# A change to a kernel

A Trainium2 kernel in Tile. Each change is traced through the code before it is run; then its result is given, and at the end why.

## The inputs

From the reference program:

~~~python
kernel_name = 'mk_recurrent_d2_jaxref_r8_93f330'
~~~

The reference program's inputs, by name, type and shape:

~~~text
L0_attn_x: float32 [32, 256, 128]
L0_attn_ln1_g: float32 [2, 128]
L0_attn_ln1_b: float32 [2, 128]
L0_attn_ln2_g: float32 [2, 128]
L0_attn_ln2_b: float32 [2, 128]
L0_attn_wq: float32 [2, 128, 128]
L0_attn_bq: float32 [2, 128]
L0_attn_wk: float32 [2, 128, 128]
L0_attn_bk: float32 [2, 128]
L0_attn_wv: float32 [2, 128, 128]
L0_attn_bv: float32 [2, 128]
L0_attn_wo: float32 [2, 128, 128]
L0_attn_w1: float32 [2, 128, 512]
L0_attn_b1: float32 [2, 512]
L0_attn_w2: float32 [2, 512, 128]
L0_ffn_router_w: float32 [64, 128]
L0_ffn_w_gate: float32 [64, 128, 96]
L0_ffn_w_up: float32 [64, 128, 96]
L0_ffn_w_down: float32 [64, 96, 128]
L0_ffn_ws_gate_up: float32 [128, 192]
L0_ffn_ws_down: float32 [96, 128]
L1_attn_Wq: float32 [128, 128]
L1_attn_bq: float32 [128]
L1_attn_Wk: float32 [2, 128, 128]
L1_attn_bk: float32 [2, 128]
L1_attn_Wv: float32 [2, 128, 128]
L1_attn_bv: float32 [2, 128]
L1_attn_Wo: float32 [128, 128]
L1_attn_bo: float32 [128]
L1_attn_ln_g: float32 [128]
L1_attn_ln_b: float32 [128]
L1_ffn_gate_w: float32 [128, 32]
L1_ffn_shared_gate_w: float32 [128, 256]
L1_ffn_shared_up_w: float32 [128, 256]
L1_ffn_shared_down_w: float32 [256, 128]
L1_ffn_routed_gate_w: float32 [32, 128, 256]
L1_ffn_routed_up_w: float32 [32, 128, 256]
L1_ffn_routed_down_w: float32 [32, 256, 128]
~~~

## The kernel

This version passes the check below. Parts that the changes do not touch are left out, as marked.

~~~python
from contextlib import ExitStack
import concourse.bass as bass
import concourse.tile as tile
from concourse import mybir
from concourse._compat import with_exitstack
F32 = mybir.dt.float32
I32 = mybir.dt.int32
U32 = mybir.dt.uint32
AF = mybir.ActivationFunctionType
ALU = mybir.AluOpType
AX = mybir.AxisListType
PSUM = bass.MemoryType.PSUM
DRAM = bass.MemoryType.DRAM
P = 128
BATCH, SEQ, D = 32, 256, 128
T = BATCH * SEQ
NT = T // P
GT = 4
NG = NT // GT
GW = GT * P
LAYERS, HEADS, DPH, FF0 = 2, 2, 64, 512
E0, K0, C0, F0 = 64, 8, 64, 96
E1, F1 = 32, 256
H1, D1, O1 = 16, 8, 2
S1 = 96
EPS = 1e-5
HALF = T // 2
CONSTS = {"ident": P, "tri": P, "bmask": P, "bones": H1, "rotq": SEQ, "rotk": SEQ}
SMALL0 = {
    "attn": LAYERS * 4 * D, "w1": LAYERS * FF0, "w2": LAYERS * FF0, "g1": LAYERS, "b1": LAYERS,
    "g2": LAYERS, "b2": LAYERS, "bq": LAYERS, "bk": LAYERS, "bv": LAYERS, "fb": LAYERS * 4,
    "router": E0, "sgu": 2 * F0,
}
SMALL1 = {
    "wq": D, "wkv": 4 * D, "wo": D, "bq": 1, "lg": 1, "lb": 1, "router": E1,
    "sg": F1, "su": F1, "sd": F1,
}
def columns(sizes):
    at, out = 0, {}
    for name, n in sizes.items():
        out[name] = (at, at + n)
        at += n
    return out, at
@with_exitstack
def recurrent_kernel(ctx: ExitStack, tc: tile.TileContext, x, consts, small0, wsd, wgu, wd, small1, bias1, wr, out):
    nc = tc.nc
    vec, act, pool, pe, sp = nc.vector, nc.scalar, nc.gpsimd, nc.tensor, nc.sync
    def bcast(ap, axis, n):
        ap = ap.unsqueeze(axis)
        return ap.broadcast_to([n if i == axis else s for i, s in enumerate(ap.shape)])
    keep = ctx.enter_context(tc.tile_pool(name="keep", bufs=1))
    dram = ctx.enter_context(tc.tile_pool(name="dram", bufs=1, space=DRAM))
    psum = ctx.enter_context(tc.tile_pool(name="psum", bufs=4, space=PSUM))
    def bank(tag="mm", bufs=2):
        return psum.tile([P, GW], F32, tag=tag, name=f"ps_{tag}", bufs=bufs)
    tab0 = dram.tile([T + P, D + E0], F32, name="tab0")
    moe0 = dram.tile([T + P, D], F32, name="moe0")
    xslot = dram.tile([S1 * P, D], F32, name="xslot")
    yslot = dram.tile([S1 * P, D], F32, name="yslot")
    def rows(ap, g):
        return ap[g * GW : (g + 1) * GW].rearrange("(t p) d -> p t d", p=P)
    s_all = keep.tile([P, NT, D], F32, name="s_all")
    cc, n_cc = columns(CONSTS)
    con = keep.tile([P, n_cc], F32, name="con")
    sp.dma_start(con, consts)
    def const(name):
        return con[:, cc[name][0] : cc[name][1]]
    ident = const("ident")
    zero = keep.tile([P, GW], F32, name="zero")
    pool.memset(zero, 0.0)
    half = keep.tile([P, 1], F32, name="half")
    vec.memset(half, 0.5)
    power = keep.tile([P, GT], F32, name="power")
    vec.memset(power, -0.5)
    flat = xslot.rearrange("(p a b) d -> p a (b d)", p=P, b=GW // D)
    sp.dma_start(flat, bcast(zero, 1, S1 * D // GW))
    sp.dma_start(tab0[T:], zero[:, : D + E0])
    sp.dma_start(moe0[T:], zero[:, :D])
    def normed(wk, src, dst):
        st = wk.tile([P, GT, 6], F32, name="bn_st")
        mv = wk.tile([P, GT, 2], F32, name="bn_mv", bufs=3)
        rs = wk.tile([P, 2, GT], F32, name="bn_rs", bufs=3)
        for j in range(GT):
            vec.bn_stats(st[:, j], src[:, j])
            vec.bn_aggr(mv[:, j], st[:, j])
        pool.tensor_scalar(rs[:, 0], mv[:, :, 1], 1.0, EPS, ALU.mult, ALU.add)
        pool.tensor_tensor(rs[:, 0], rs[:, 0], power, ALU.pow)
        pool.tensor_scalar(rs[:, 1], mv[:, :, 0], -1.0, 0.0, ALU.mult, ALU.add)
        for j in range(GT):
            pool.tensor_scalar(dst[:, j], src[:, j], rs[:, 1, j : j + 1], rs[:, 0, j : j + 1], ALU.add, ALU.mult)
    def transposed(src):
        ps = bank("tr", 2)
        for j in range(GT):
            pe.transpose(ps[:, j * P : (j + 1) * P], src[:, j], ident)
        return ps
    with ExitStack() as c0:
        w0 = c0.enter_context(tc.tile_pool(name="w0", bufs=1))
        wk = c0.enter_context(tc.tile_pool(name="wk0", bufs=2))
        s0, n_s0 = columns(SMALL0)
        sw = w0.tile([P, n_s0], F32, name="sw0")
        sp.dma_start(sw, small0)
        sd = w0.tile([F0, D], F32, name="sd0")
        sp.dma_start(sd, wsd)
        def par(name, at=0, n=None):
            a, b = s0[name]
            return sw[:, a + at : b if n is None else a + at + n]
        key = w0.tile([P, HALF], F32, name="key")
        fold = w0.tile([P, LAYERS, 7], F32, name="fold")
        for l in range(LAYERS):
            ps = bank()
            for i in range(7):
                w = par("attn", (4 * l + i) * D, D) if i < 3 else par("w1", l * FF0 + (i - 3) * P, P)
                pe.matmul(ps[:, i : i + 1], w, par(("b1", "b2")[i >= 3], l, 1), start=True, stop=True)
            for i, name in enumerate(("bq", "bk", "bv")):
                vec.tensor_tensor(fold[:, l, i : i + 1], ps[:, i : i + 1], par(name, l, 1), ALU.add)
            vec.tensor_tensor(fold[:, l, 3:], ps[:, 3:7], par("fb", 4 * l, 4), ALU.add)
            vec.tensor_scalar(fold[:, l, 3:], fold[:, l, 3:], 1.702, None, ALU.mult)
            vec.tensor_scalar(par("attn", 4 * l * D, 3 * D), par("attn", 4 * l * D, 3 * D), par("g1", l, 1), None, ALU.mult)
            vec.tensor_scalar(par("w1", l * FF0, FF0), par("w1", l * FF0, FF0), par("g2", l, 1), None, ALU.mult)
        vec.tensor_scalar(par("w2"), par("w2"), 1.0 / 1.702, None, ALU.mult)
        def after(ins, earlier):
            for e in earlier:
                tc.add_manual_dep(ins.ins, e.ins.name, order, reason="by function table")
        order = mybir.DependencyInfo(mybir.DependencyClass.NoSync, mybir.DependencyReason.DATA)
        iot = w0.tile([P, GW], F32, name="iot")
        pool.iota(iot, [[-1, GW]], base=GW, channel_multiplier=0, allow_small_or_imprecise_dtypes=True)
        ciota = w0.tile([E0, C0], F32, name="ciota")
        pool.iota(ciota, [[1, C0]], base=0, channel_multiplier=0, allow_small_or_imprecise_dtypes=True)
        half_of = NG // 2
        sel = None
        for q in range(NG):
            g = q // 2 + q % 2 * half_of
            tl = slice(g * GT, (g + 1) * GT)
            xn = s_all[:, tl]
            xi = wk.tile([P, GT, D], F32, tag="z", name="x_in", bufs=4)
            sp.dma_start(xi, rows(x, g))
            normed(wk, xi, xn)
            sp.dma_start(rows(tab0, g)[:, :, :D], xn)
            ps = transposed(xn)
            xt = wk.tile([P, GW], F32, tag="xt", name="xt", bufs=4)
            act.copy(xt, ps)
            lg = bank()
            for j in range(GT):
                pe.matmul(lg[:, j * E0 : (j + 1) * E0], xt[:, j * P : (j + 1) * P], par("router"), start=True, stop=True)
            lg3 = lg[:, : GT * E0].rearrange("p (t e) -> p t e", e=E0)
            nm = wk.tile([P, GT], F32, name="r_nm")
            vec.tensor_reduce(nm, lg3, AX.X, ALU.max, negate=True)
            ex = wk.tile([P, GT, E0], F32, name="r_ex")
            rep = wk.tile([P, GT, E0], F32, name="r_rep")
            m8 = wk.tile([P, GT, K0], F32, name="r_m8")
            for j in range(GT):
                act.activation(ex[:, j], lg3[:, j], AF.Exp, bias=nm[:, j : j + 1])
                vec.max(m8[:, j], ex[:, j])
                vec.match_replace(out=rep[:, j], in_to_replace=m8[:, j], in_values=ex[:, j], imm_value=-1.0)
            den = wk.tile([P, GT], F32, name="r_den")
            vec.tensor_reduce(den, m8, AX.X, ALU.add)
            vec.reciprocal(den, den)
            if g < half_of:
                sel = wk.tile([P, GT, 2, E0], F32, name="sel")
            pick = sel[:, :, g // half_of]
            vec.tensor_scalar(pick, rep, 0.0, None, ALU.is_lt)
            wt = wk.tile([P, GT, E0], F32, name="r_wt")
            vec.tensor_tensor(wt, pick, ex, ALU.mult)
            vec.tensor_tensor(wt, wt, bcast(den, 2, E0), ALU.mult)
            sp.dma_start(rows(tab0, g)[:, :, D:], wt)
            gp, up = bank(), bank()
            pe.matmul(gp[:F0], par("sgu", 0, F0), xt, start=True, stop=True)
            pe.matmul(up[:F0], par("sgu", F0, F0), xt, start=True, stop=True)
            th = wk.tile([F0, GW], F32, tag="m_th", name="s_th")
            act.activation(th, gp[:F0], AF.Tanh, scale=0.5)
            vec.scalar_tensor_tensor(th, th, 1.0, gp[:F0], ALU.add, ALU.mult)
            hs = wk.tile([F0, GW], F32, tag="a_at", name="s_h")
            vec.tensor_tensor(hs, th, up[:F0], ALU.mult)
            yp = bank()
            for j in range(GT):
                pe.matmul(yp[:, j * D : (j + 1) * D], hs[:, j * P : (j + 1) * P], sd, start=True, stop=True)
            ys = wk.tile([P, GT, D], F32, tag="a_v", name="s_y", bufs=4)
            act.mul(ys, yp.rearrange("p (t d) -> p t d", d=D), 0.5)
            sp.dma_start(rows(moe0, g), ys)
            if g < half_of:
                continue
            ps = bank("tr", 2)
            for j in range(GT):
                pe.transpose(ps[:, j * P : (j + 1) * P], sel[:, j].rearrange("p h e -> p (h e)"), ident)
            at = g - half_of
            vec.scalar_tensor_tensor(
                key[:, at * GW : (at + 1) * GW], iot, float(HALF - (at + 1) * GW), ps, ALU.add, ALU.mult
            )
        cand = w0.tile([P, C0], F32, name="cand")
        for r in range(C0 // 8):
            c8 = cand[:, r * 8 : (r + 1) * 8]
            vec.max(c8, key)
            vec.match_replace(out=key, in_to_replace=c8, in_values=key, imm_value=0.0)
        both = w0.tile([E0, 2 * C0], F32, name="both")
        vec.tensor_scalar(both[:, :C0], cand[:E0], 0.0, float(HALF), ALU.is_gt, ALU.mult)
        vec.tensor_tensor(both[:, :C0], both[:, :C0], cand[:E0], ALU.add)
        ps = bank()
        pe.matmul(ps[:E0, :C0], ident[:, E0:], cand, start=True, stop=True)
        vec.tensor_copy(both[:, C0:], ps[:E0, :C0])
        first = w0.tile([E0, C0], F32, name="first")
        for r in range(C0 // 8):
            c8 = first[:, r * 8 : (r + 1) * 8]
            vec.max(c8, both)
            vec.match_replace(out=both, in_to_replace=c8, in_values=both, imm_value=0.0)
        slot = w0.tile([E0, 2, C0], F32, name="slot")
        vec.scalar_tensor_tensor(slot[:, 0], first, 0.0, ciota, ALU.is_equal, ALU.mult)
        vec.tensor_tensor(slot[:, 0], slot[:, 0], first, ALU.subtract)
        vec.tensor_scalar(slot[:, 0], slot[:, 0], float(T), None, ALU.add)
        vec.tensor_copy(slot[:, 1], slot[:, 0])
        ps = bank()
        pe.transpose(ps[:, :E0], slot.rearrange("e h c -> e (h c)"), ident[:E0, :E0])
        gidx = w0.tile([P, E0 // 2], I32, name="gidx")
        sidx = w0.tile([C0, E0], I32, name="sidx")
        pairs = ps[:, :E0].rearrange("p (j h) -> p j h", h=2)
        vec.tensor_copy(gidx[:C0], pairs[:C0, :, 0])
        vec.tensor_copy(gidx[C0:], pairs[C0:, :, 1])
        vec.tensor_copy(sidx, ps[:C0, :E0])
        def experts(q):
            wg = wk.tile([P, 4, 2 * F0], F32, name="e_wg")
            sp.dma_start(wg, wgu[:, 4 * q : 4 * q + 4])
            wdn = wk.tile([F0, 4, D], F32, name="e_wd")
            sp.dma_start(wdn, wd[:, 4 * q : 4 * q + 4])
            gx = wk.tile([P, 2, D + E0], F32, name="e_gx")
            pt = bank("tr", 2)
            for h in range(2):
                pool.indirect_dma_start(
                    out=gx[:, h], out_offset=None, in_=tab0,
                    in_offset=bass.IndirectOffsetOnAxis(ap=gidx[:, 2 * q + h : 2 * q + h + 1], axis=0),
                )
                pe.transpose(pt[:, h * P : (h + 1) * P], gx[:, h, :D], ident)
            yield
            xg = wk.tile([P, 4 * C0], F32, tag="r_ex", name="e_xg")
            act.copy(xg, pt[:, : 4 * C0])
            gu = bank()
            for u in range(2):
                for e in range(4):
                    pe.matmul(
                        gu[:F0, (4 * u + e) * C0 : (4 * u + e + 1) * C0], wg[:, e, u * F0 : (u + 1) * F0],
                        xg[:, e * C0 : (e + 1) * C0], start=True, stop=True,
                    )
            yield
            th = wk.tile([F0, 4 * C0], F32, tag="m_th", name="e_th")
            act.activation(th, gu[:F0, : 4 * C0], AF.Tanh, scale=0.5)
            vec.scalar_tensor_tensor(th, th, 1.0, gu[:F0, : 4 * C0], ALU.add, ALU.mult)
            hs = wk.tile([F0, 4 * C0], F32, tag="r_rep", name="e_h")
            vec.tensor_tensor(hs, th, gu[:F0, 4 * C0 :], ALU.mult)
            yp = bank()
            for e in range(4):
                at = (e % 2) * C0
                pe.matmul(
                    yp[at : at + C0, (e // 2) * D : (e // 2 + 1) * D], hs[:, e * C0 : (e + 1) * C0], wdn[:, e],
                    start=True, stop=True,
                )
            yield
            ye = wk.tile([C0, 4, D], F32, name="e_y")
            for e in range(4):
                at, col = (e % 2) * C0, D + 4 * q + e
                vec.tensor_scalar(
                    ye[:, e], yp[at : at + C0, (e // 2) * D : (e // 2 + 1) * D],
                    gx[at : at + C0, e // 2, col : col + 1], 0.5, ALU.mult, ALU.mult,
                )
                pool.indirect_dma_start(
                    out=moe0, out_offset=bass.IndirectOffsetOnAxis(ap=sidx[:, 4 * q + e : 4 * q + e + 1], axis=0),
                    in_=ye[:, e], in_offset=None, compute_op=ALU.add,
                )
                yield
        order_of = [(0, 0), (1, 0), (2, 0), (0, 1)]
        for p in range(3, NG // 2):
            order_of += [(p, 0), (p - 2, 1)]
        order_of += [(p, 1) for p in range(NG // 2 - 2, NG // 2)]
        def norm_t(g, copy):
            xs = s_all[:, g * GT : (g + 1) * GT]
            z = wk.tile([P, GT, D], F32, name="z", bufs=4)
            normed(wk, xs, z)
            yield
            ps = transposed(z)
            xt = wk.tile([P, GW], F32, tag="xt", name="xt", bufs=4)
            copy(xt, ps)
            yield xt
        def project(g, l, got):
            xt = None
            for xt in norm_t(g, act.copy):
                yield
            w = [par("attn", (4 * l + i) * D, D) for i in range(3)]
            qk = []
            for i, rot in enumerate(("rotq", "rotk")):
                ps = bank()
                pe.matmul(ps, w[i], xt, start=True, stop=True)
                t = wk.tile([P, GW], F32, name=f"a_qk{i}", bufs=4)
                vec.scalar_tensor_tensor(
                    t.rearrange("p (b s) -> p b s", s=SEQ), ps.rearrange("p (b s) -> p b s", s=SEQ),
                    fold[:, l, i : i + 1], bcast(const(rot), 1, 2), ALU.add, ALU.mult,
                )
                qk.append(t)
                yield
            ps = bank()
            for j in range(GT):
                pe.matmul(ps[:, j * D : (j + 1) * D], xt[:, j * P : (j + 1) * P], w[2], start=True, stop=True)
            v = wk.tile([P, GT, D], F32, name="a_v", bufs=4)
            act.copy(v, ps.rearrange("p (t d) -> p t d", d=D))
            got[g] = (qk, v)
            yield
        def softmax(gs, l, qkv, exps, before):
            at = {}
            def scores(g, b):
                qk, v = qkv[g]
                sc = psum.tile([P, HEADS, GW], F32, tag="sc", name="ps_sc", bufs=2)
                for j in range(2):
                    q0 = (2 * b + j) * P
                    for h in range(HEADS):
                        hd = slice(h * DPH, (h + 1) * DPH)
                        pe.matmul(
                            sc[:, h, j * SEQ : (j + 1) * SEQ], qk[0][hd, q0 : q0 + P],
                            qk[1][hd, b * SEQ : (b + 1) * SEQ], start=True, stop=True,
                        )
                nm = wk.tile([P, 4], F32, name="a_nm", bufs=4)
                vec.tensor_reduce(nm, sc.rearrange("p h (j k) -> p (h j) k", k=SEQ), AX.X, ALU.max, negate=True)
                return sc, nm
            def exp(g, b, sc, nm):
                pr = wk.tile([P, 4, SEQ], F32, name="a_pr", bufs=3)
                su = wk.tile([P, 4], F32, name="a_su", bufs=4)
# ... lines 322 to 337 left out
            def turn(g, b, pr):
                pt = wk.tile([P, 2, HEADS, SEQ], F32, name="a_pt", bufs=3)
                for k in range(2):
                    pts = bank("tr", 2)
                    for n in range(4):
                        pe.transpose(pts[:, n * P : (n + 1) * P], pr[:, n, k * P : (k + 1) * P], ident)
                    (act.copy, vec.tensor_copy)[k](pt[:, k], pts.rearrange("p (h q) -> p h q", q=SEQ))
                return (pt,)
            def mix(g, b, pt):
# ... lines 347 to 354 left out
                if b == 0:
                    at[g] = wk.tile([P, GW], F32, name="a_at")
                act.activation(at[g][:, b * SEQ : (b + 1) * SEQ], av[:, :SEQ], AF.Identity, bias=fold[:, l, 2:3])
                return ()
            def add(g, b):
                if b == 0:
                    return None
                ps = bank()
                for j in range(GT):
                    pe.matmul(
                        ps[:, j * D : (j + 1) * D], at[g][:, j * P : (j + 1) * P], par("attn", (4 * l + 3) * D, D),
                        start=True, stop=True,
                    )
                xs = s_all[:, g * GT : (g + 1) * GT]
                vec.tensor_tensor(xs, ps.rearrange("p (t d) -> p t d", d=D), xs, ALU.add)
                return None
            stages = (scores, exp, turn, mix, add)
            items = [(g, b) for g in gs for b in range(2)]
            live = {}
            for t in range(len(items) + len(stages) - 1):
                for n in reversed(range(len(stages))):
                    if 0 <= t - n < len(items):
                        g, b = items[t - n]
                        live[g, b] = stages[n](g, b, *live.pop((g, b), ()))
                        yield
        def widen(xt, l, got, g, silus, before):
            hs = []
            for f in range(4):
                ps = bank()
                pe.matmul(ps, par("w1", l * FF0 + f * P, P), xt, start=True, stop=True)
                h = wk.tile([P, GW], F32, name="m_h", bufs=12)
                ins = act.activation(h, ps, AF.Silu, bias=fold[:, l, 3 + f : 4 + f], scale=1.702)
                after(ins, before)
                silus.append(ins)
                hs.append(h)
                yield
            got[g] = hs
        def second_norm(g, got):
            for got[g] in norm_t(g, act.copy):
                yield
        def narrow(g, l, hs):
            ps = bank()
            for j in range(GT):
                for f in range(4):
                    pe.matmul(
                        ps[:, j * D : (j + 1) * D], hs[f][:, j * P : (j + 1) * P], par("w2", l * FF0 + f * D, D),
                        start=f == 0, stop=f == 3,
                    )
                if j % 2:
                    yield
            xs = s_all[:, g * GT : (g + 1) * GT]
            vec.tensor_tensor(xs, ps.rearrange("p (t d) -> p t d", d=D), xs, ALU.add)
            yield
        def run(*steps):
            steps = list(steps)
            while steps:
                for s in list(steps):
                    if next(s, steps) is steps:
                        steps.remove(s)
                    yield
        def drain(s):
            for _ in s:
                pass
        units = len(order_of)
        def unit(k):
            p, l = order_of[k]
            return (2 * p, 2 * p + 1), l
        qkv, wide, mid = {}, {}, {}
        drain(run(*(project(g, unit(0)[1], qkv) for g in unit(0)[0])))
        silus = []
        def beside(k, exps, new):
            if 1 <= k <= units:
                yield from run(*(second_norm(g, mid) for g in unit(k - 1)[0]))
            if 2 <= k:
                gs, l = unit(k - 2)
                yield from run(*(narrow(g, l, wide.pop(g)) for g in gs))
            if k + 1 < units:
                gs, l = unit(k + 1)
                yield from run(*(project(g, l, qkv) for g in gs))
            if 1 <= k <= units:
                gs, l = unit(k - 1)
                yield from run(*(widen(mid.pop(g), l, wide, g, new, exps) for g in gs))
        for k in range(units + 2):
            exps, new = [], []
            steps = [beside(k, exps, new)]
            if k < units:
                gs, l = unit(k)
                steps = [softmax(gs, l, qkv, exps, silus), *steps, experts(k)]
            drain(run(*steps))
            silus = new
    w1p = ctx.enter_context(tc.tile_pool(name="w1", bufs=1))
    wk = ctx.enter_context(tc.tile_pool(name="wk1", bufs=2))
    s1, n_s1 = columns(SMALL1)
    sw1 = w1p.tile([P, n_s1], F32, name="sw1")
    sp.dma_start(sw1, small1)
    bias = w1p.tile([P, 5 * D], F32, name="bias1")
    sp.dma_start(bias, bias1.broadcast_to([P, 5 * D]))
    def par1(name, at=0, n=None):
        a, b = s1[name]
        return sw1[:, a + at : b if n is None else a + at + n]
    vec.tensor_tensor(par1("wq"), par1("wq"), ident, ALU.add)
    wkv4 = par1("wkv").rearrange("p (k d) -> p k d", d=D)
    vec.tensor_tensor(wkv4, wkv4, bcast(ident, 1, 4), ALU.add)
    xt_all = w1p.tile([P, T], F32, name="xt_all")
    x_all = w1p.tile([P, NT, D], F32, name="x_all")
    hot = w1p.tile([P, NT, E1], F32, name="hot")
    ones = w1p.tile([P, P], F32, name="ones")
    vec.memset(ones, 1.0)
    eiota = w1p.tile([P, E1], F32, name="eiota")
    pool.iota(eiota, [[1, E1]], base=0, channel_multiplier=0, allow_small_or_imprecise_dtypes=True)
    siota = w1p.tile([P, S1], F32, name="siota")
    pool.iota(siota, [[P, S1]], base=0, channel_multiplier=0, allow_small_or_imprecise_dtypes=True)
    piota = w1p.tile([P, 1], F32, name="piota")
    pool.iota(piota, [[0, 1]], base=0, channel_multiplier=1, allow_small_or_imprecise_dtypes=True)
    for g in range(NG):
        tl = slice(g * GT, (g + 1) * GT)
        gr = wk.tile([P, GT, D], F32, tag="gate", name="c_g")
        sp.dma_start(gr, rows(moe0, g))
        sp.dma_start(x_all[:, tl], rows(x, g))
        act.activation(gr, gr, AF.Silu)
        vec.tensor_tensor(gr, gr, s_all[:, tl], ALU.mult)
        vec.tensor_tensor(x_all[:, tl], x_all[:, tl], gr, ALU.add)
        xn = wk.tile([P, GT, D], F32, tag="tok", name="c_xn", bufs=3)
        normed(wk, x_all[:, tl], xn)
        ps = transposed(xn)
        act.copy(xt_all[:, g * GW : (g + 1) * GW], ps)
        lp = bank()
        for j in range(GT):
            pe.matmul(
                lp[:, j * E1 : (j + 1) * E1], xt_all[:, (g * GT + j) * P : (g * GT + j + 1) * P], par1("router"),
                start=True, stop=True,
            )
        lg = wk.tile([P, GT, E1], F32, name="c_lg")
        vec.tensor_copy(lg, lp[:, : GT * E1].rearrange("p (t e) -> p t e", e=E1))
        m8 = wk.tile([P, GT, 8], F32, name="c_m8")
        i8 = wk.tile([P, GT, 8], U32, name="c_i8")
        for j in range(GT):
            vec.max(m8[:, j], lg[:, j])
            vec.max_index(i8[:, j], m8[:, j], lg[:, j])
        fi = wk.tile([P, GT], F32, name="c_fi")
        vec.tensor_copy(fi, i8[:, :, 0])
        vec.tensor_tensor(hot[:, tl], bcast(eiota, 1, GT), bcast(fi, 2, E1), ALU.is_equal)
        score = wk.tile([P, GT], F32, name="c_sc")
        act.activation(score, m8[:, :, 0], AF.Tanh, scale=0.5)
        vec.tensor_scalar(score, score, 0.5, 0.5, ALU.mult, ALU.add)
        for j in range(GT):
            vec.tensor_scalar(s_all[:, g * GT + j], xn[:, j], score[:, j : j + 1], None, ALU.mult)
    dest = w1p.tile([P, NT], I32, name="dest")
    widx = w1p.tile([P, S1], I32, name="widx")
    with tc.tile_pool(name="route", bufs=1) as rt:
        tot = rt.tile([P, E1, NT + 1], F32, name="tot")
# ... lines 506 to 512 left out
        cnt = rt.tile([P, E1], F32, name="cnt")
        vec.tensor_reduce(cnt, tot[:, :, :NT], AX.X, ALU.add)
        pad = rt.tile([P, E1], I32, name="pad")
        vec.tensor_scalar(pad, cnt, float(P - 1), None, ALU.add)
        vec.tensor_scalar(pad, pad, 7, 7, ALU.logical_shift_right, ALU.logical_shift_left)
        padf = rt.tile([P, E1], F32, name="padf")
        vec.tensor_copy(padf, pad)
        vec.tensor_tensor(tot[:, :, NT], padf, cnt, ALU.subtract)
        run = rt.tile([P, E1, NT + 1], F32, name="run")
        tflat, rflat = (t.rearrange("p e t -> p (e t)") for t in (tot, run))
        vec.tensor_tensor_scan(rflat, ones[:, :1].broadcast_to([P, E1 * (NT + 1)]), tflat, 0.0, ALU.mult, ALU.add)
        owner = rt.tile([P, S1], F32, name="owner")
        for q in range(8):
            sq = slice(q * S1 // 8, (q + 1) * S1 // 8)
            tmp = wk.tile([P, S1 // 8, E1], F32, tag="tok", name="tmp", bufs=3)
# ... lines 528 to 532 left out
        place = rt.tile([P, NT], F32, name="place")
        for q in range(nq):
# ... lines 535 to 537 left out
            pos = wk.tile([P, NT // nq, E1], F32, tag="l_q2", name="pos")
# ... lines 539 to 546 left out
        ins = pool.indirect_dma_start(
            out=xslot, out_offset=bass.IndirectOffsetOnAxis(ap=dest[:, t : t + 1], axis=0),
            in_=s_all[:, t], in_offset=None,
        )
# ... lines 551 to 555 left out
    def linear_attention(g):
        xt = xt_all[:, g * GW : (g + 1) * GW]
        ps = bank()
        pe.matmul(ps, par1("wq"), xt, start=True, stop=True)
        qf = wk.tile([P, GW], F32, tag="l_q", name="l_q")
        act.activation(qf, ps, AF.Silu, bias=par1("bq"))
        q2 = wk.tile([P, GW], F32, tag="l_q2", name="l_q2")
        act.activation(q2, qf, AF.Square, bias=half)
        vec.tensor_scalar(qf, qf, 0.5, None, ALU.add)
        ps = bank()
        for j in range(GT):
            pe.matmul(ps[:, j * H1 : (j + 1) * H1], q2[:, j * P : (j + 1) * P], const("bones"), start=True, stop=True)
        norms = wk.tile([P, GT * (1 + O1) * H1], F32, name="l_n")
# ... lines 569 to 571 left out
        kf = wk.tile([P, GT, O1 * D], F32, name="l_k")
        vf = wk.tile([P, GT, O1 * D], F32, name="l_v")
# ... lines 574 to 580 left out
        k2 = wk.tile([P, GT * O1 * H1, D1], F32, tag="l_k2", name="l_k2")
        kflat = kf.rearrange("p t (h d) -> p (t h) d", d=D1)
        act.activation(k2, kflat, AF.Square, bias=half)
# ... lines 584 to 589 left out
        ps = bank("tr", 2)
# ... lines 591 to 599 left out
        st = wk.tile([P, 2, D], F32, name="l_st")
        vec.tensor_tensor(st, st4[:, 0], bcast(const("bmask"), 1, 2), ALU.mult)
        vec.tensor_tensor(st, st4[:, 1], st, ALU.mult)
        ps = bank()
        for j in range(GT):
            pe.matmul(ps[:, j * D : (j + 1) * D], qf[:, j * P : (j + 1) * P], st[:, j // 2], start=True, stop=True)
        o = wk.tile([P, GT, D], F32, tag="tok", name="l_o", bufs=3)
# ... lines 607 to 611 left out
        ps = transposed(o)
        ot = wk.tile([P, GW], F32, tag="chan", name="l_ot", bufs=3)
        act.activation(ot, ps, AF.Identity, bias=par1("lb"), scale=par1("lg"))
        yield
        ps = bank()
# ... lines 617 to 622 left out
    def routed(i):
        xg = wk.tile([P, GT, D], F32, tag="tok", name="e_x", bufs=3)
        ins = sp.dma_start(xg, rows(xslot, i))
        for s in sent[-8:]:
            tc.add_manual_dep(ins.ins, s.ins.name, waits, reason="reads what all the scatters wrote")
        ps = transposed(xg)
        xt = wk.tile([P, GW], F32, tag="chan", name="e_xt", bufs=3)
        act.copy(xt, ps)
        ys = wk.tile([P, GT, D], F32, tag="l_q", name="e_ys")
        for j in range(GT):
            wt = wk.tile([P, 3 * F1], F32, name="e_w", bufs=4)
# ... lines 634 to 643 left out
            hs = wk.tile([P, F1], F32, name="e_hs", bufs=3)
# ... lines 645 to 654 left out
    def finish(g):
        tl = slice(g * GT, (g + 1) * GT)
        xt = xt_all[:, g * GW : (g + 1) * GW]
        hs = wk.tile([P, 2, GW], F32, tag="l_k2", name="f_h")
# ... lines 659 to 664 left out
        ps = bank("tr", 2)
# ... lines 666 to 671 left out
        gr = wk.tile([P, GT, D], F32, tag="gate", name="f_g")
# ... lines 673 to 689 left out
_OUTS = [((BATCH, SEQ, D), "float32")]
def _constants():
# ... lines 692 to 697 left out
    rot[:, :32] = np.tile(np.sin(rad), (1, 2)) + sign * np.tile(np.cos(rad), (1, 2))
    rot = np.tile(rot.T, (HEADS, 1))
# ... lines 700 to 709 left out
def _laid_out(a):
    import numpy as np
    def by_row(w):
        return w.reshape(-1, P, w.shape[-1]).transpose(1, 0, 2).reshape(P, -1)
    def col(v):
        return np.ascontiguousarray(v.reshape(-1, P).T)
    p0, p1 = "L0_attn_", "L1_attn_"
# ... lines 717 to 741 left out
def kernel(**inputs):
# ... lines 743 to 749 left out
    for name, a in _laid_out({k: _np.asarray(v) for k, v in inputs.items()}).items():
        a = _np.ascontiguousarray(a)
        arrays[f"in_{name}_dram"] = a
        args.append(nc.dram_tensor(f"in_{name}_dram", a.shape, _mybir.dt.from_np(a.dtype), kind="ExternalInput").ap())
    for i, (shape, dtype) in enumerate(_OUTS):
        dt = _mybir.dt.from_np(_np.dtype(dtype))
        args.append(nc.dram_tensor(f"out_{i}_dram", shape, dt, kind="ExternalOutput").ap())
# ... lines 757 to 763 left out
~~~

## The check

Each version is built for the chip and then run in the instruction-level simulator with its race detector on. The run must end, and the outputs must be finite and agree with the reference within bounds. A version can fail by a data race, a semaphore race, a deadlock, NaN or inf, wrong values, a read of memory that it has not written, or a refusal by the build. The simulator fills memory that was never written with NaN and refuses most reads of bytes that still belong to an earlier tile. Tile gives a tile its slot at its first write; tiles of one tag take their slots in the order in which the code first writes them, while other ready work may be reordered; a deadlock over slots is found when the kernel is built. The race detector takes semaphore waits and drains, with what follows from them, as order. Queue order serves between TensorE's matmuls and transposes, except in the row-tile case below; on another engine it does not order a compute instruction's write after an earlier compute instruction's read, whatever the distance. It also counts as data races, when nothing orders them, two engines on one PSUM bank and 32-partition quadrant, reads included; two matmuls from different row tiles of one tiling mode into one bank and quadrant; and two Pool instructions in which different Q7 cores both read or both write the same 16 partitions, the cores being counted from each operand's start partition. A wait on an engine's compute instruction covers its earlier compute instructions. Most reads of SBUF or PSUM bytes last written under another tensor's name are refused, padding included.

## Change 1, to the kernel above

~~~diff
--- before.py
+++ after.py
@@ -24,7 +24,6 @@
 H1, D1, O1 = 16, 8, 2
 S1 = 96
 EPS = 1e-5
-HALF = T // 2
 CONSTS = {"ident": P, "tri": P, "bmask": P, "bones": H1, "rotq": SEQ, "rotk": SEQ}
 SMALL0 = {
     "attn": LAYERS * 4 * D, "w1": LAYERS * FF0, "w2": LAYERS * FF0, "g1": LAYERS, "b1": LAYERS,
@@ -53,7 +52,7 @@
     psum = ctx.enter_context(tc.tile_pool(name="psum", bufs=4, space=PSUM))
     def bank(tag="mm", bufs=2):
         return psum.tile([P, GW], F32, tag=tag, name=f"ps_{tag}", bufs=bufs)
-    tab0 = dram.tile([T + P, D + E0], F32, name="tab0")
+    tab0 = dram.tile([T + P, D + E0 + 1], F32, name="tab0")
     moe0 = dram.tile([T + P, D], F32, name="moe0")
     xslot = dram.tile([S1 * P, D], F32, name="xslot")
     yslot = dram.tile([S1 * P, D], F32, name="yslot")
@@ -62,7 +61,6 @@
     s_all = keep.tile([P, NT, D], F32, name="s_all")
     cc, n_cc = columns(CONSTS)
     con = keep.tile([P, n_cc], F32, name="con")
-    sp.dma_start(con, consts)
     def const(name):
         return con[:, cc[name][0] : cc[name][1]]
     ident = const("ident")
@@ -72,10 +70,6 @@
     vec.memset(half, 0.5)
     power = keep.tile([P, GT], F32, name="power")
     vec.memset(power, -0.5)
-    flat = xslot.rearrange("(p a b) d -> p a (b d)", p=P, b=GW // D)
-    sp.dma_start(flat, bcast(zero, 1, S1 * D // GW))
-    sp.dma_start(tab0[T:], zero[:, : D + E0])
-    sp.dma_start(moe0[T:], zero[:, :D])
     def normed(wk, src, dst):
         st = wk.tile([P, GT, 6], F32, name="bn_st")
         mv = wk.tile([P, GT, 2], F32, name="bn_mv", bufs=3)
@@ -98,13 +92,21 @@
         wk = c0.enter_context(tc.tile_pool(name="wk0", bufs=2))
         s0, n_s0 = columns(SMALL0)
         sw = w0.tile([P, n_s0], F32, name="sw0")
+        sd = w0.tile([F0, D], F32, name="sd0")
+        def fetch(g):
+            xi = wk.tile([P, GT, D], F32, name="x_in", bufs=4)
+            sp.dma_start(xi, rows(x, g))
+            return xi
+        fetched = {g: fetch(g) for g in range(2)}
+        sp.dma_start(con, consts)
         sp.dma_start(sw, small0)
-        sd = w0.tile([F0, D], F32, name="sd0")
+        fetched.update({g: fetch(g) for g in range(2, 4)})
         sp.dma_start(sd, wsd)
+        sp.dma_start(tab0[T:], zero[:, : D + E0 + 1])
+        sp.dma_start(moe0[T:], zero[:, :D])
         def par(name, at=0, n=None):
             a, b = s0[name]
             return sw[:, a + at : b if n is None else a + at + n]
-        key = w0.tile([P, HALF], F32, name="key")
         fold = w0.tile([P, LAYERS, 7], F32, name="fold")
         for l in range(LAYERS):
             ps = bank()
@@ -123,114 +125,123 @@
                 tc.add_manual_dep(ins.ins, e.ins.name, order, reason="by function table")
         order = mybir.DependencyInfo(mybir.DependencyClass.NoSync, mybir.DependencyReason.DATA)
         iot = w0.tile([P, GW], F32, name="iot")
-        pool.iota(iot, [[-1, GW]], base=GW, channel_multiplier=0, allow_small_or_imprecise_dtypes=True)
+        for h in range(2):
+            pool.iota(iot[h * E0 : (h + 1) * E0], [[-1, GW]], base=T - h * GW, channel_multiplier=0, allow_small_or_imprecise_dtypes=True)
         ciota = w0.tile([E0, C0], F32, name="ciota")
         pool.iota(ciota, [[1, C0]], base=0, channel_multiplier=0, allow_small_or_imprecise_dtypes=True)
-        half_of = NG // 2
-        sel = None
-        for q in range(NG):
-            g = q // 2 + q % 2 * half_of
-            tl = slice(g * GT, (g + 1) * GT)
-            xn = s_all[:, tl]
-            xi = wk.tile([P, GT, D], F32, tag="z", name="x_in", bufs=4)
-            sp.dma_start(xi, rows(x, g))
-            normed(wk, xi, xn)
-            sp.dma_start(rows(tab0, g)[:, :, :D], xn)
-            ps = transposed(xn)
-            xt = wk.tile([P, GW], F32, tag="xt", name="xt", bufs=4)
-            act.copy(xt, ps)
-            lg = bank()
+        cand = w0.tile([P, NG // 4, C0], F32, name="cand")
+        keys, lent = {}, {}
+        def enter(p):
+            sel = wk.tile([P, GT, 2, E0], F32, name="sel")
+            for h in range(2):
+                g = 2 * p + h
+                xn = s_all[:, g * GT : (g + 1) * GT]
+                xi = fetched.pop(g, None) or fetch(g)
+                normed(wk, xi, xn)
+                yield
+                sp.dma_start(rows(tab0, g)[:, :, :D], xn)
+                ps = transposed(xn)
+                xt = wk.tile([P, GW], F32, name="xs", bufs=4)
+                act.copy(xt, ps)
+                lent[g] = xt
+                yield
+                lg = bank()
+                for j in range(GT):
+                    pe.matmul(lg[:, j * E0 : (j + 1) * E0], xt[:, j * P : (j + 1) * P], par("router"), start=True, stop=True)
+                lg3 = lg[:, : GT * E0].rearrange("p (t e) -> p t e", e=E0)
+                nm = wk.tile([P, GT], F32, name="r_nm")
+                vec.tensor_reduce(nm, lg3, AX.X, ALU.max, negate=True)
+                ex = wk.tile([P, GT, E0], F32, name="r_ex")
+                rep = wk.tile([P, GT, E0], F32, name="r_rep")
+                m8 = wk.tile([P, GT, K0], F32, name="r_m8")
+                for j in range(GT):
+                    act.activation(ex[:, j], lg3[:, j], AF.Exp, bias=nm[:, j : j + 1])
+                yield
+                for j in range(GT):
+                    vec.max(m8[:, j], ex[:, j])
+                    vec.match_replace(out=rep[:, j], in_to_replace=m8[:, j], in_values=ex[:, j], imm_value=-1.0)
+                wt = wk.tile([P, GT, E0 + 1], F32, name="r_wt")
+                vec.tensor_reduce(wt[:, :, E0], m8, AX.X, ALU.add)
+                vec.reciprocal(wt[:, :, E0], wt[:, :, E0])
+                vec.tensor_scalar(sel[:, :, h], rep, 0.0, None, ALU.is_lt)
+                vec.tensor_tensor(wt[:, :, :E0], sel[:, :, h], ex, ALU.mult)
+                sp.dma_start(rows(tab0, g)[:, :, D:], wt)
+                yield
+            ps = bank("tr", 2)
             for j in range(GT):
-                pe.matmul(lg[:, j * E0 : (j + 1) * E0], xt[:, j * P : (j + 1) * P], par("router"), start=True, stop=True)
-            lg3 = lg[:, : GT * E0].rearrange("p (t e) -> p t e", e=E0)
-            nm = wk.tile([P, GT], F32, name="r_nm")
-            vec.tensor_reduce(nm, lg3, AX.X, ALU.max, negate=True)
-            ex = wk.tile([P, GT, E0], F32, name="r_ex")
-            rep = wk.tile([P, GT, E0], F32, name="r_rep")
-            m8 = wk.tile([P, GT, K0], F32, name="r_m8")
-            for j in range(GT):
-                act.activation(ex[:, j], lg3[:, j], AF.Exp, bias=nm[:, j : j + 1])
-                vec.max(m8[:, j], ex[:, j])
-                vec.match_replace(out=rep[:, j], in_to_replace=m8[:, j], in_values=ex[:, j], imm_value=-1.0)
-            den = wk.tile([P, GT], F32, name="r_den")
-            vec.tensor_reduce(den, m8, AX.X, ALU.add)
-            vec.reciprocal(den, den)
-            if g < half_of:
-                sel = wk.tile([P, GT, 2, E0], F32, name="sel")
-            pick = sel[:, :, g // half_of]
-            vec.tensor_scalar(pick, rep, 0.0, None, ALU.is_lt)
-            wt = wk.tile([P, GT, E0], F32, name="r_wt")
-            vec.tensor_tensor(wt, pick, ex, ALU.mult)
-            vec.tensor_tensor(wt, wt, bcast(den, 2, E0), ALU.mult)
-            sp.dma_start(rows(tab0, g)[:, :, D:], wt)
+                pe.transpose(ps[:, j * P : (j + 1) * P], sel[:, j].rearrange("p h e -> p (h e)"), ident)
+            if p % 2 == 0:
+                keys[p // 2] = wk.tile([P, 2 * GW], F32, name="key")
+            vec.scalar_tensor_tensor(
+                keys[p // 2][:, p % 2 * GW : (p % 2 + 1) * GW], iot, float(-2 * p * GW), ps, ALU.add, ALU.mult
+            )
+            yield
+        def shared(g, silus, before):
+            xt = lent.pop(g)
             gp, up = bank(), bank()
             pe.matmul(gp[:F0], par("sgu", 0, F0), xt, start=True, stop=True)
             pe.matmul(up[:F0], par("sgu", F0, F0), xt, start=True, stop=True)
-            th = wk.tile([F0, GW], F32, tag="m_th", name="s_th")
-            act.activation(th, gp[:F0], AF.Tanh, scale=0.5)
-            vec.scalar_tensor_tensor(th, th, 1.0, gp[:F0], ALU.add, ALU.mult)
-            hs = wk.tile([F0, GW], F32, tag="a_at", name="s_h")
-            vec.tensor_tensor(hs, th, up[:F0], ALU.mult)
+            hs = wk.tile([F0, GW], F32, tag="h", name="s_h")
+            ins = act.activation(hs, gp[:F0], AF.Silu)
+            after(ins, before)
+            silus.append(ins)
+            vec.tensor_tensor(hs, hs, up[:F0], ALU.mult)
+            yield
             yp = bank()
             for j in range(GT):
                 pe.matmul(yp[:, j * D : (j + 1) * D], hs[:, j * P : (j + 1) * P], sd, start=True, stop=True)
-            ys = wk.tile([P, GT, D], F32, tag="a_v", name="s_y", bufs=4)
-            act.mul(ys, yp.rearrange("p (t d) -> p t d", d=D), 0.5)
+            ys = wk.tile([P, GT, D], F32, tag="y", name="s_y")
+            act.copy(ys, yp.rearrange("p (t d) -> p t d", d=D))
             sp.dma_start(rows(moe0, g), ys)
-            if g < half_of:
-                continue
-            ps = bank("tr", 2)
-            for j in range(GT):
-                pe.transpose(ps[:, j * P : (j + 1) * P], sel[:, j].rearrange("p h e -> p (h e)"), ident)
-            at = g - half_of
-            vec.scalar_tensor_tensor(
-                key[:, at * GW : (at + 1) * GW], iot, float(HALF - (at + 1) * GW), ps, ALU.add, ALU.mult
-            )
-        cand = w0.tile([P, C0], F32, name="cand")
-        for r in range(C0 // 8):
-            c8 = cand[:, r * 8 : (r + 1) * 8]
-            vec.max(c8, key)
-            vec.match_replace(out=key, in_to_replace=c8, in_values=key, imm_value=0.0)
-        both = w0.tile([E0, 2 * C0], F32, name="both")
-        vec.tensor_scalar(both[:, :C0], cand[:E0], 0.0, float(HALF), ALU.is_gt, ALU.mult)
-        vec.tensor_tensor(both[:, :C0], both[:, :C0], cand[:E0], ALU.add)
-        ps = bank()
-        pe.matmul(ps[:E0, :C0], ident[:, E0:], cand, start=True, stop=True)
-        vec.tensor_copy(both[:, C0:], ps[:E0, :C0])
-        first = w0.tile([E0, C0], F32, name="first")
-        for r in range(C0 // 8):
-            c8 = first[:, r * 8 : (r + 1) * 8]
-            vec.max(c8, both)
-            vec.match_replace(out=both, in_to_replace=c8, in_values=both, imm_value=0.0)
-        slot = w0.tile([E0, 2, C0], F32, name="slot")
-        vec.scalar_tensor_tensor(slot[:, 0], first, 0.0, ciota, ALU.is_equal, ALU.mult)
-        vec.tensor_tensor(slot[:, 0], slot[:, 0], first, ALU.subtract)
-        vec.tensor_scalar(slot[:, 0], slot[:, 0], float(T), None, ALU.add)
-        vec.tensor_copy(slot[:, 1], slot[:, 0])
-        ps = bank()
-        pe.transpose(ps[:, :E0], slot.rearrange("e h c -> e (h c)"), ident[:E0, :E0])
+            yield
+        def largest(dst, src):
+            for r in range(C0 // 8):
+                c8 = dst[:, r * 8 : (r + 1) * 8]
+                vec.max(c8, src)
+                vec.match_replace(out=src, in_to_replace=c8, in_values=src, imm_value=0.0)
+                yield
         gidx = w0.tile([P, E0 // 2], I32, name="gidx")
         sidx = w0.tile([C0, E0], I32, name="sidx")
-        pairs = ps[:, :E0].rearrange("p (j h) -> p j h", h=2)
-        vec.tensor_copy(gidx[:C0], pairs[:C0, :, 0])
-        vec.tensor_copy(gidx[C0:], pairs[C0:, :, 1])
-        vec.tensor_copy(sidx, ps[:C0, :E0])
-        def experts(q):
+        def places():
+            top = w0.tile([P, C0], F32, name="top")
+            yield from largest(top, cand.rearrange("p q c -> p (q c)"))
+            both = w0.tile([E0, 2 * C0], F32, name="both")
+            vec.tensor_copy(both[:, :C0], top[:E0])
+            ps = bank()
+            pe.matmul(ps[:E0, :C0], ident[:, E0:], top, start=True, stop=True)
+            vec.tensor_copy(both[:, C0:], ps[:E0, :C0])
+            first = w0.tile([E0, C0], F32, name="first")
+            yield from largest(first, both)
+            slot = w0.tile([E0, 2, C0], F32, name="slot")
+            vec.scalar_tensor_tensor(slot[:, 0], first, 0.0, ciota, ALU.is_equal, ALU.mult)
+            vec.tensor_tensor(slot[:, 0], slot[:, 0], first, ALU.subtract)
+            vec.tensor_scalar(slot[:, 0], slot[:, 0], float(T), None, ALU.add)
+            vec.tensor_copy(slot[:, 1], slot[:, 0])
+            ps = bank()
+            pe.transpose(ps[:, :E0], slot.rearrange("e h c -> e (h c)"), ident[:E0, :E0])
+            pairs = ps[:, :E0].rearrange("p (j h) -> p j h", h=2)
+            vec.tensor_copy(gidx[:C0], pairs[:C0, :, 0])
+            vec.tensor_copy(gidx[C0:], pairs[C0:, :, 1])
+            vec.tensor_copy(sidx, ps[:C0, :E0])
+            yield
+        def experts(q, silus, before):
             wg = wk.tile([P, 4, 2 * F0], F32, name="e_wg")
             sp.dma_start(wg, wgu[:, 4 * q : 4 * q + 4])
             wdn = wk.tile([F0, 4, D], F32, name="e_wd")
             sp.dma_start(wdn, wd[:, 4 * q : 4 * q + 4])
-            gx = wk.tile([P, 2, D + E0], F32, name="e_gx")
-            pt = bank("tr", 2)
+            gx = wk.tile([P, 2, D + E0 + 1], F32, name="e_gx")
             for h in range(2):
                 pool.indirect_dma_start(
                     out=gx[:, h], out_offset=None, in_=tab0,
                     in_offset=bass.IndirectOffsetOnAxis(ap=gidx[:, 2 * q + h : 2 * q + h + 1], axis=0),
                 )
+                yield
+            pt = bank("tr", 2)
+            for h in range(2):
                 pe.transpose(pt[:, h * P : (h + 1) * P], gx[:, h, :D], ident)
-            yield
-            xg = wk.tile([P, 4 * C0], F32, tag="r_ex", name="e_xg")
+            xg = wk.tile([P, 4 * C0], F32, name="e_xg")
             act.copy(xg, pt[:, : 4 * C0])
+            yield
             gu = bank()
             for u in range(2):
                 for e in range(4):
@@ -238,12 +249,12 @@
                         gu[:F0, (4 * u + e) * C0 : (4 * u + e + 1) * C0], wg[:, e, u * F0 : (u + 1) * F0],
                         xg[:, e * C0 : (e + 1) * C0], start=True, stop=True,
                     )
-            yield
-            th = wk.tile([F0, 4 * C0], F32, tag="m_th", name="e_th")
-            act.activation(th, gu[:F0, : 4 * C0], AF.Tanh, scale=0.5)
-            vec.scalar_tensor_tensor(th, th, 1.0, gu[:F0, : 4 * C0], ALU.add, ALU.mult)
-            hs = wk.tile([F0, 4 * C0], F32, tag="r_rep", name="e_h")
-            vec.tensor_tensor(hs, th, gu[:F0, 4 * C0 :], ALU.mult)
+            hs = wk.tile([F0, 4 * C0], F32, tag="h", name="e_h")
+            ins = act.activation(hs, gu[:F0, : 4 * C0], AF.Silu)
+            after(ins, before)
+            silus.append(ins)
+            vec.tensor_tensor(hs, hs, gu[:F0, 4 * C0 :], ALU.mult)
+            yield
             yp = bank()
             for e in range(4):
                 at = (e % 2) * C0
@@ -252,12 +263,12 @@
                     start=True, stop=True,
                 )
             yield
-            ye = wk.tile([C0, 4, D], F32, name="e_y")
+            ye = wk.tile([C0, 4, D], F32, tag="y", name="e_y")
             for e in range(4):
                 at, col = (e % 2) * C0, D + 4 * q + e
                 vec.tensor_scalar(
-                    ye[:, e], yp[at : at + C0, (e // 2) * D : (e // 2 + 1) * D],
-                    gx[at : at + C0, e // 2, col : col + 1], 0.5, ALU.mult, ALU.mult,
+                    ye[:, e], yp[at : at + C0, (e // 2) * D : (e // 2 + 1) * D], gx[at : at + C0, e // 2, col : col + 1],
+                    gx[at : at + C0, e // 2, D + E0 :], ALU.mult, ALU.mult,
                 )
                 pool.indirect_dma_start(
                     out=moe0, out_offset=bass.IndirectOffsetOnAxis(ap=sidx[:, 4 * q + e : 4 * q + e + 1], axis=0),
@@ -420,26 +431,42 @@
             p, l = order_of[k]
             return (2 * p, 2 * p + 1), l
         qkv, wide, mid = {}, {}, {}
+        drain(enter(0))
         drain(run(*(project(g, unit(0)[1], qkv) for g in unit(0)[0])))
         silus = []
+        entries = {0: (1,), 1: (2, 3), 2: (4, 5), 3: (6, 7)}
         def beside(k, exps, new):
             if 1 <= k <= units:
                 yield from run(*(second_norm(g, mid) for g in unit(k - 1)[0]))
             if 2 <= k:
                 gs, l = unit(k - 2)
                 yield from run(*(narrow(g, l, wide.pop(g)) for g in gs))
+            for p in entries.get(k, ()):
+                yield from enter(p)
             if k + 1 < units:
                 gs, l = unit(k + 1)
                 yield from run(*(project(g, l, qkv) for g in gs))
             if 1 <= k <= units:
                 gs, l = unit(k - 1)
                 yield from run(*(widen(mid.pop(g), l, wide, g, new, exps) for g in gs))
+            for g in list(lent):
+                yield from shared(g, new, exps)
+        def choose(k):
+            if 1 <= k <= NG // 4:
+                q = k - 1
+                yield from largest(cand[:, q], keys.pop(q))
+            if k == NG // 4 + 1:
+                yield from places()
         for k in range(units + 2):
             exps, new = [], []
-            steps = [beside(k, exps, new)]
+            if k == 2:
+                flat = xslot.rearrange("(p a b) d -> p a (b d)", p=P, b=GW // D)
+                sp.dma_start(flat, bcast(zero, 1, S1 * D // GW))
+            steps = [beside(k, exps, new), choose(k)]
+            steps += [experts(q, new, exps) for q in range(E0 // 4) if q // 2 + 6 == k]
             if k < units:
                 gs, l = unit(k)
-                steps = [softmax(gs, l, qkv, exps, silus), *steps, experts(k)]
+                steps = [softmax(gs, l, qkv, exps, silus), *steps]
             drain(run(*steps))
             silus = new
     w1p = ctx.enter_context(tc.tile_pool(name="w1", bufs=1))
~~~

### Trace

**1. Hunks, in order.**
- `HALF` is removed, along with the old `key` tile that used it.
- `tab0` widens to 193 columns. The `con` load, the `tab0[T:]` and `moe0[T:]` zero writes and the `xslot` zero write move.
- `fetch` gives `x_in` its own tag with 4 bufs. Groups 0..3 are loaded first.
- `iot` is written by two Pool iotas, on partitions 0..63 and 64..127.
- `enter(p)` replaces the router loop. New tags are `xs` (4), `key` (2), `h` (2), `y` (2) and `e_xg` (2). `r_wt` is 65 wide.
- `shared` and `experts` use Silu with order edges. `largest` and `places` select in stages.
- The main loop gains `entries`, `choose(k)` and two experts per k.

**2. Space.** Sizes are padded to 32 B.
- `keep`: 32768+3648+2048+64 = 38528.
- `w0`: 13408+512+64+2048+256+1024+128+256+256+512+256+512 = 19232.
- `wk0`:
  - bn tiles 384, `x_in` 8192, `xs` 8192, `sel` 4096, `r_*` 64+2048+2048+256+2112;
  - `key` 8192, `h` 4096, `y` 4096, `e_wg` 6144, `e_wd` 4096, `e_gx` 3136, `e_xg` 2048;
  - `z` 8192, `xt` 8192, `a_qk` 16384, `a_v` 8192, `a_nm` and `a_su` 256, `a_pr` 12288, `a_pt` 12288, `a_at` 4096, `m_h` 24576. Sum 153664.

The total is 211424. The Trainium skill's SBUF page gives about 208 KiB usable. That leaves about 1,400 B. Tiles in the unseen parts of `exp` and `mix` are not known, and the printed ones fit.

**3. Does the key still encode the token?** `base=T - h * GW`, step -1, plus `float(-2 * p * GW)` gives T - (2p+h)·512 - i, which is T - token.
- p=0, h=0, i=0 gives 8192. p=7, h=1, i=511 gives 8192-512-511-7168 = 1.
- All values are positive and exact in fp32. `enter(p)` handles g = 2p+h, so partition h·64+e matches the transposed `sel`.

**4. Are the staged maxima complete?** `keys[q]` collects p = 2q and 2q+1.
- `entries` places p=1 at k=0, 2 and 3 at k=1, 6 and 7 at k=3, with p=0 before the loop.
- `choose(1)` pops `keys[0]`, and `choose(4)` pops `keys[3]`, made at k=3.
- `cand` is 4×64 per partition, so its top 64 are the earliest 64 of that parity. `both` merges the parities. An empty place becomes `ciota`+T, a unique spare row.

`places` runs at k=5 and the first experts at k=6, so `gidx` and `sidx` are written before use.

**5. Are weights and Silu equal to the old arithmetic?** `wt[:, :, E0]` holds the reciprocal of the sum, and `gx[..., D + E0 :]` is one column of 193. The product yp·w·(1/sum) equals the old one. The old (tanh(g/2)+1)·g·up·0.5 is silu(g)·up, so dropping the 0.5 is right. Both pointer scalars are fp32 from one tile. Row T and after carry zeros from `zero[:, : D + E0 + 1]`. Values hold.

**6. Do the slots close?**
- `xs`: g 0..3 are live at k=0, and `shared` drains all of `lent` before k=1 writes g=4.
- `x_in`: g=4 waits for `normed` of g=0, issued earlier.
- `key`: `keys[2]` at k=2 needs `keys[0]`, finished at k=1.
- `h`, `y`, `e_gx`, `e_wg`, `e_xg`: two experts at a time, two slots each, and the previous pair has ended.
- `mm`: both experts hold `yp` across yields, so a later `bank()` write waits for their `tensor_scalar` readers. Those need only `yp`, `gx` and a `y` slot freed by older scatters. None needs the waiting bank, so they can be scheduled ahead.
- Silu edges go only to `exps` already traced, and the next exps to an earlier `new`. No edge points forward.

**7. Early reads?** `con` is loaded before the first transpose. `sd`, the `tab0` tail and the `moe0` tail are written before `shared`, a gather or a scatter uses them. `xslot` is zeroed at k=2, long before the scatters. Both halves of each `key` tile are written before `largest` reads it. All 193 `tab0` columns are written by k=3. None is read early.

**8. What about DRAM accumulates from two experts?** Both scatters name the whole `moe0` as `out`, so Tile's write-after-write tracking orders them on completion.

**9. Do the two Pool iotas conflict with neighbours?** The new line is `pool.iota(iot[h * E0 : (h + 1) * E0], ...)`. For h=1 the operand starts at partition 64 and spans 64.
- Counted from the operand's start, Q7 core 0 writes partitions 64..79, core 1 writes 80..95, core 2 writes 96..111 and core 3 writes 112..127.
- Before it on Pool stands `pool.memset(zero, 0.0)`, on 128 partitions, where core 4 writes 64..79 and core 7 writes 112..127.
- After it come `normed`'s `pool.tensor_scalar(rs[:, 0], ...)` and the `dst[:, j]` writes, also on 128 partitions, with cores 4..7 on 64..127.

So different cores write the same 16 partitions. The stated check counts that, both-read cases included, so the condition is about partitions and does not need common bytes.

**10. Is any wait between them?** `iot` and `zero` are different tiles, so no data dependency links memset and iota. `rs` is a third tile; its first Pool write waits for Vector's `bn_aggr`, which waits for the `x_in` DMA. The first printed reader of `iot` is Vector's `scalar_tensor_tensor` at the end of `enter(0)`, after `normed` for g=0 and g=1. The Trainium skill's GPSIMD page says consecutive Pool instructions are not a barrier between the Q7 cores, so queue order does not serve. The old iota started at partition 0, with each core on its own partitions; the h=0 iota and `ciota` still do. No printed line closes this one. Whether the builder adds a Pool wait of its own is unknown.

**11. Weighing.** Arithmetic, slots and first writes hold, and space fits narrowly. The one open place is the iota on partitions 64..127 beside full-width Pool writes without a wait. The likeliest failure is therefore a data race reported on Pool. The forecast stays moderate, since a builder wait or a byte-based test would let the version pass.

Verdict before the run: it fails with a data race (chance of passing: 45 in 100).

### Result

The version passed the check.

## Why change 1 passed

A near version deadlocked:

~~~text
DeadlockException: Deadlock detected!
Tile xs_570 (needed by I-571, InstTensorCopy from kernel.py::145) is waiting for a slot of tag 'xs' (without tag= or offset=, a tile's tag is its name) of pool 'wk0' (bufs=4); all of that tag's slots are held by xs_161, xs_215, xs_377, xs_469.
Tile x_in_1782 (needed by I-1783, InstDMACopy from kernel.py::98) is waiting for a slot of tag 'x_in' (without tag= or offset=, a tile's tag is its name) of pool 'wk0' (bufs=4); all of that tag's slots are held by x_in_1031, x_in_1122, x_in_1228, x_in_1309.
[cut]
~~~

From that version to this one:

~~~diff
--- before.py
+++ after.py
@@ -435,5 +435,5 @@
         drain(run(*(project(g, unit(0)[1], qkv) for g in unit(0)[0])))
         silus = []
-        entries = {0: (1, 2), 1: (3, 4), 2: (5, 6), 3: (7,)}
+        entries = {0: (1,), 1: (2, 3), 2: (4, 5), 3: (6, 7)}
         def beside(k, exps, new):
             if 1 <= k <= units:
~~~

The easiest break is in the four slots of tag `xs`. `enter` writes one tile per group and keeps it in `lent` until `shared` reads it.

With `entries = {0: (1,), 1: (2, 3), 2: (4, 5), 3: (6, 7)}`, groups 0 to 3 are lent by the end of `beside(0)`. Its closing `for g in list(lent)` empties them all, and k = 1, 2 and 3 each lend four more.

The near version had `0: (1, 2)`. Group 4's `act.copy(xt, ps)` then needed a fifth slot while groups 0 to 3 held four. The message names this: `xs_570` waits on `xs_161`, `xs_215`, `xs_377` and `xs_469`.

Freeing a slot needs `shared`, whose `gp, up = bank(), bank()` come later in the code than group 4's `lg = bank()`. Tiles of one tag are first written in code order. So `gp` follows `lg`, `lg` reads the missing `xt`, and `xt` waits for `shared`: likely the cycle, since the printed message stops before any bank. The `x_in_1782` line is likely a consequence.

The deciding rule, code order of first writes within a tag, comes from the statement about Tile under the check; the message gives the slot count. No program was built there, so no chip is involved.

The trace in hindsight. Step 11 went wrong. It took `pool.iota(iot[h * E0 : (h + 1) * E0], ...)` beside full-width Pool writes such as `pool.memset(zero, 0.0)` as the likeliest failure, although step 10 had ended only with "Whether the builder adds a Pool wait of its own is unknown". The core count of step 9 is right and the hazard is real on trn2, but step 11 assumed that the wait was missing. The code contains no hand-written semaphores: Tile generates them all, so the absence of a printed wait was no evidence. The run does not show whether a wait was added for this pair or another wait already ordered the two, and the pass settles nothing about a chip.

Step 6 did close the real risk, with `shared` draining `lent` before group 4, but did not say that the `mm` order of `lg` before `gp` likely makes a fifth tile fatal; `entries` and `bufs=4` show the count. The byte sums in step 2 recount correctly to 211424.

To carry over. When a tile is held across generator steps, count the live tiles of its tag at each trip, and check whether the reader that frees one must first take a slot of another tag behind a tile that waits for it.
